# A change to a kernel

A Trainium2 kernel in Tile. Each change is traced through the code before it is run; then its result is given, and at the end why.

## The inputs

From the reference program:

~~~python
kernel_name = 'mk_recurrent_d1_jaxref_r4_1ce301'
~~~

The reference program's inputs, by name, type and shape:

~~~text
L0_attn_x: float32 [2, 2048, 256]
L0_attn_W_qkv: float32 [768, 256]
L0_attn_W_proj: float32 [256, 256]
L0_attn_b_proj: float32 [256]
L0_attn_ln_gamma: float32 [256]
L0_attn_ln_beta: float32 [256]
L0_attn_spatial_centers: float32 [256, 2]
L0_ffn_wqkv: float32 [2, 256, 1536]
L0_ffn_q_scale: float32 [2, 64]
L0_ffn_k_scale: float32 [2, 64]
L0_ffn_wo: float32 [2, 512, 256]
L0_ffn_ln_g: float32 [2, 256]
L0_ffn_ln_b: float32 [2, 256]
L0_ffn_w1: float32 [2, 256, 1364]
L0_ffn_b1: float32 [2, 1364]
L0_ffn_w2: float32 [2, 682, 256]
L0_ffn_b2: float32 [2, 256]
~~~

## The kernel

This version passes the check below.

~~~python
from contextlib import ExitStack
import numpy as np
import concourse.bass as bass
import concourse.tile as tile
from concourse import mybir
from concourse._compat import with_exitstack
from concourse.bass_isa import ReduceOp
from concourse.masks import make_identity
F32 = mybir.dt.float32
AF = mybir.ActivationFunctionType
ALU = mybir.AluOpType
AX = mybir.AxisListType
PSUM = bass.MemoryType.PSUM
B, N, D = 2, 2048, 256
P = 128
NT = N // P
CH = 512
NCH = N // CH
TPC = CH // P
EPS = 1e-5
NG, GH, HD, HP = 4, 4, 16, 32
NC_SP = 256
DEPTH, H2, HD2, INNER = 2, 8, 64, 512
HID = 682
NM = (HID + P - 1) // P
MASKED = -1e30
@with_exitstack
def gated_recurrent_kernel(ctx: ExitStack, tc: tile.TileContext, t: dict, out: bass.AP):
    nc = tc.nc
    xf = t["x"].rearrange("b n d -> (b n) d")
    x_ch = xf.rearrange("(c t p) d -> c p t d", t=TPC, p=P)
    out_ch = out.rearrange("b n d -> (b n) d").rearrange("(c t p) d -> c p t d", t=TPC, p=P)
    const = ctx.enter_context(tc.tile_pool(name="const", bufs=1))
    wpool = ctx.enter_context(tc.tile_pool(name="wpool", bufs=1))
    ident = const.tile([P, P], F32, name="ident")
    make_identity(nc, ident)
    eps_t = const.tile([P, 1], F32, name="eps_t")
    nc.gpsimd.memset(eps_t, EPS)
    mean_w = const.tile([P, P], F32, name="mean_w")
    nc.gpsimd.memset(mean_w, 1.0 / D)
    vecs = const.tile([P, DEPTH, 2 * NM + 6], F32, name="vecs")
    nc.scalar.dma_start(vecs, t["vecs"])
    b2_row = const.tile([P, D], F32, name="b2_row")
    nc.scalar.dma_start(b2_row, t["b2"][DEPTH - 1 : DEPTH, :].to_broadcast([P, D]))
    xA = [const.tile([P, 2, N + 1], F32, name=f"xA{b}") for b in range(B)]
    for b in range(B):
        nc.gpsimd.memset(xA[b][:, :, 0:1], 0.0)
    s_all = const.tile([P, B * NT, D], F32, name="s_all")
    with tc.tile_pool(name="ln", bufs=2) as lp, tc.tile_pool(name="ln1", bufs=1) as lp1, tc.tile_pool(
        name="ln_ps", bufs=4, space=PSUM
    ) as lps:
        gam = lp1.tile([P, D], F32, name="gam")
        nc.scalar.dma_start(gam, t["ln_gamma"][None, :].to_broadcast([P, D]))
        bet = lp1.tile([P, D], F32, name="bet")
        nc.scalar.dma_start(bet, t["ln_beta"][None, :].to_broadcast([P, D]))
        bpr = lp1.tile([P, D], F32, name="bpr")
        nc.scalar.dma_start(bpr, t["b_proj"][None, :].to_broadcast([P, D]))
        nc.vector.tensor_add(bet, bet, bpr)
        def stats(src, c, tag):
            mv = lp.tile([P, TPC, 2], F32, tag=f"mv{tag}", name=f"mv{tag}_{c}")
            for i in range(TPC):
                st = lp.tile([P, 6], F32, tag=f"st{tag}", name=f"st{tag}_{c}_{i}", bufs=4)
                nc.vector.bn_stats(st, src[:, i, :])
                nc.vector.bn_aggr(mv[:, i, :], st)
            rs = lp.tile([P, TPC], F32, tag=f"rs{tag}", name=f"rs{tag}_{c}")
            nc.scalar.activation(rs, mv[:, :, 1], AF.Sqrt, bias=eps_t)
            nc.vector.reciprocal(rs, rs)
            return mv, rs
        for c in range(B * NCH):
            b, cc = divmod(c, NCH)
            xt = lp.tile([P, TPC, D], F32, tag="xt", name=f"xt_{c}", bufs=3)
            nc.sync.dma_start(xt, x_ch[c])
            mv, rs = stats(xt, c, "a")
            xn = lp.tile([P, TPC, D], F32, tag="xn", name=f"xn_{c}")
            for i in range(TPC):
                nc.vector.tensor_scalar(
                    xn[:, i, :], xt[:, i, :], mv[:, i, 0:1], rs[:, i : i + 1], ALU.subtract, ALU.mult
                )
            for k in range(2):
                pt = lps.tile([P, CH], F32, tag="pt", name=f"pt_{c}_{k}")
                for i in range(TPC):
                    nc.tensor.transpose(pt[:, i * P : (i + 1) * P], xn[:, i, k * P : (k + 1) * P], ident)
                nc.scalar.copy(xA[b][:, k, 1 + cc * CH : 1 + (cc + 1) * CH], pt)
            mv, rs = stats(xn, c, "b")
            sl = s_all[:, c * TPC : (c + 1) * TPC, :]
            for i in range(TPC):
                nc.vector.tensor_scalar(
                    sl[:, i, :], xn[:, i, :], mv[:, i, 0:1], rs[:, i : i + 1], ALU.subtract, ALU.mult
                )
            nc.gpsimd.tensor_mul(sl, sl, gam[:, None, :].to_broadcast([P, TPC, D]))
            nc.gpsimd.tensor_add(sl, sl, bet[:, None, :].to_broadcast([P, TPC, D]))
    global_attention(tc, t, xA, s_all, ident)
    ffn_branch(tc, t, wpool, xA, s_all, ident, eps_t, mean_w, vecs, b2_row, x_ch, out_ch)
def spatial_bias(tc, t, pool):
    nc = tc.nc
    bias = pool.tile([P, 2, NC_SP], F32, name="bias")
    bias_last = pool.tile([1, NC_SP], F32, name="bias_last")
    with tc.tile_pool(name="sb", bufs=1) as sp:
        cb = sp.tile([P, NC_SP, 2], F32, name="cb")
        nc.sync.dma_start(
            cb.rearrange("p n c -> p (n c)"),
            t["centers"].rearrange("n c -> (n c)")[None, :].to_broadcast([P, 2 * NC_SP]),
        )
        cp = sp.tile([P, 3, 2], F32, name="cp")
        nc.gpsimd.memset(cp, 0.0)
        nc.sync.dma_start(cp[1:P, 0, :], t["centers"][0 : P - 1, :])
        nc.sync.dma_start(cp[:, 1, :], t["centers"][P - 1 : 2 * P - 1, :])
        nc.sync.dma_start(cp[0:1, 2, :], t["centers"][2 * P - 1 : 2 * P, :])
        dy = sp.tile([P, NC_SP], F32, name="dy")
        for kt in range(3):
            rows = P if kt < 2 else 1
            d = bias[:, kt, :] if kt < 2 else bias_last
            nc.vector.tensor_scalar(d, cb[:rows, :, 0], cp[:rows, kt, 0:1], None, ALU.subtract)
            nc.vector.tensor_mul(d, d, d)
            nc.vector.tensor_scalar(dy[:rows], cb[:rows, :, 1], cp[:rows, kt, 1:2], None, ALU.subtract)
            nc.vector.tensor_mul(dy[:rows], dy[:rows], dy[:rows])
            nc.vector.tensor_add(d, d, dy[:rows])
            nc.scalar.activation(d, d, AF.Sqrt)
        nc.vector.memset(bias[0:1, 0, :], 0.0)
        mx = sp.tile([P, 1], F32, name="mx")
        nc.vector.tensor_reduce(mx, bias.rearrange("p k n -> p (k n)"), AX.X, ALU.max)
        mx1 = sp.tile([1, 1], F32, name="mx1")
        nc.vector.tensor_reduce(mx1, bias_last, AX.X, ALU.max)
        nc.vector.tensor_max(mx[0:1], mx[0:1], mx1)
        mxa = sp.tile([P, 1], F32, name="mxa")
        nc.gpsimd.partition_all_reduce(mxa, mx, P, ReduceOp.max)
        on = sp.tile([P, 1], F32, name="on")
        nc.vector.tensor_scalar(on, mxa, 1e-6, -0.1, ALU.is_gt, ALU.mult)
        co = sp.tile([P, 1], F32, name="co")
        nc.vector.tensor_scalar_max(co, mxa, 1e-6)
        nc.vector.reciprocal(co, co)
        nc.vector.tensor_mul(co, co, on)
        nc.vector.tensor_scalar_mul(bias, bias, co)
        nc.vector.tensor_scalar_mul(bias_last, bias_last, co[0:1])
    return bias, bias_last
def global_attention(tc, t, xA, s_all, ident):
    nc = tc.nc
    with ExitStack() as ctx:
        cp = ctx.enter_context(tc.tile_pool(name="ga_c", bufs=1))
        bias, bias_last = spatial_bias(tc, t, cp)
        p2 = ctx.enter_context(tc.tile_pool(name="ga_2", bufs=2))
        ps_s = ctx.enter_context(tc.tile_pool(name="ps_s", bufs=2, space=PSUM))
        ps_m = ctx.enter_context(tc.tile_pool(name="ps_m", bufs=2, space=PSUM))
        ps_o = ctx.enter_context(tc.tile_pool(name="ps_o", bufs=1, space=PSUM))
        ps_x = ctx.enter_context(tc.tile_pool(name="ps_x", bufs=1, space=PSUM))
        w = {}
        for n in ("wq", "wk", "wv"):
            w[n] = cp.tile([P, 2, NG * P], F32, name=n)
            nc.scalar.dma_start(w[n], t[n])
        wp = cp.tile([P, NG, D], F32, name="wp")
        nc.scalar.dma_start(wp, t["wp"])
        ones = cp.tile([P, 2 * P + 1], F32, name="ones")
        nc.scalar.dma_start(ones, t["ones"])
        sel, ones_row, ones_col = ones[:, :P], ones[:, P : 2 * P], ones[:, 2 * P :]
        negm = [cp.tile([P, TPC * GH, HP], F32, name=f"negm{i}") for i in range(2)]
        for m in negm:
            nc.gpsimd.memset(m, 0.0)
        def prep(b, g):
            gs = slice(g * P, (g + 1) * P)
            qT = p2.tile([P, N], F32, tag="qT", name=f"qT_{b}_{g}")
            kT = p2.tile([P, N], F32, tag="kT", name=f"kT_{b}_{g}")
            v = p2.tile([P, NT, P], F32, tag="v", name=f"v_{b}_{g}")
            for c in range(NCH):
                cs = slice(c * CH, (c + 1) * CH)
                for n, dst in (("wq", qT), ("wk", kT)):
                    ps = ps_m.tile([P, CH], F32, tag="m", name=f"pp_{b}_{g}_{c}_{n}")
                    for k in range(2):
                        nc.tensor.matmul(
                            ps, w[n][:, k, gs], xA[b][:, k, 1 + c * CH : 1 + (c + 1) * CH],
                            start=(k == 0), stop=(k == 1),
                        )
                    if n == "wq":
                        nc.scalar.activation(dst[:, cs], ps, AF.Copy, scale=HD ** -0.5)
                    else:
                        nc.scalar.activation(dst[:, cs], ps, AF.Identity, bias=ones_col)
                ps = ps_m.tile([P, TPC, P], F32, tag="m", name=f"pv_{b}_{g}_{c}")
                for i in range(TPC):
                    at = 1 + c * CH + i * P
                    for k in range(2):
                        nc.tensor.matmul(
                            ps[:, i, :], xA[b][:, k, at : at + P], w["wv"][:, k, gs],
                            start=(k == 0), stop=(k == 1),
                        )
                nc.vector.tensor_add(
                    v[:, c * TPC : (c + 1) * TPC, :], ps, ones_row[:, None, :].to_broadcast([P, TPC, P])
                )
            return qT, kT, v
        def max_steps(u, qT, kT):
            b, g, qc = u
            name = f"{b}_{g}_{qc}"
            mx = p2.tile([P, TPC * GH, NCH], F32, tag="mx", name=f"mx_{name}")
            res = {}
            def group(i, c):
                for j in range(GH):
                    rows = slice(j * HP, (j + 1) * HP)
                    ps = ps_m.tile([P, CH], F32, tag="m", name=f"pm_{name}_{i}_{c}_{j}")
                    at = qc * CH + i * P
                    nc.tensor.matmul(
                        ps, qT[rows, at : at + P], kT[rows, c * CH : (c + 1) * CH], start=True, stop=True
                    )
                    nc.vector.tensor_reduce(mx[:, i * GH + j, c : c + 1], ps, AX.X, ALU.max)
            def last():
                nm = negm[(g * NCH + qc) % 2]
                nc.vector.tensor_reduce(nm[:, :, HD : HD + 1], mx, AX.X, ALU.max, negate=True)
                ps = ps_x.tile([P, CH], F32, tag="x", name=f"pn_{name}")
                for i in range(TPC):
                    nc.tensor.transpose(
                        ps[:, i * P : (i + 1) * P],
                        nm[:, i * GH : (i + 1) * GH, :].rearrange("p j d -> p (j d)"),
                        ident,
                    )
                qa = p2.tile([P, CH], F32, tag="qa", name=f"qa_{name}")
                nc.vector.tensor_add(qa, qT[:, qc * CH : (qc + 1) * CH], ps)
                res["qa"] = qa
            steps = [(lambda i=i, c=c: group(i, c)) for i in range(TPC) for c in range(NCH)]
            return steps, last, res
        def attend(u, qa, kT, v, others, last):
            b, g, qc = u
            name = f"{b}_{g}_{qc}"
            po = ps_o.tile([P, CH], F32, tag="o", name=f"po_{name}")
            def weighted(kt, pr):
                for j in range(GH):
                    nc.tensor.matmul(
                        po[j * HP : (j + 1) * HP, :], v[:, kt, j * HP : (j + 1) * HP], pr[j // 2][:, j % 2, :],
                        start=(kt == 0), stop=(kt == NT - 1),
                    )
            before = None
            for kt in range(NT):
                pr = []
                for h in range(2):
                    ps = ps_s.tile([P, 2, CH], F32, tag="s", name=f"ps_{name}_{kt}_{h}")
                    for jj in range(2):
                        rows = slice((2 * h + jj) * HP, (2 * h + jj + 1) * HP)
                        nc.tensor.matmul(
                            ps[:, jj, :], kT[rows, kt * P : (kt + 1) * P], qa[rows, :], start=True, stop=True
                        )
                    if qc == 0 and kt < 3:
                        bt = bias[:, kt, :] if kt < 2 else bias_last
                        n = bt.shape[0]
                        sl = ps[:n, :, 1 : 1 + NC_SP]
                        nc.vector.tensor_add(sl, sl, bt[:, None, :].to_broadcast([n, 2, NC_SP]))
                    e = p2.tile([P, 2, CH], F32, tag="e", name=f"e_{name}_{kt}_{h}", bufs=5)
                    nc.scalar.activation(e, ps, AF.Exp)
                    pr.append(e)
                if before is not None:
                    weighted(*before)
                before = (kt, pr)
                for _ in range(2 if kt < 4 else 1):
                    if others:
                        others.pop(0)()
                if not others and last is not None:
                    last()
                    last = None
            weighted(*before)
            o = p2.tile([P, CH], F32, tag="o", name=f"o_{name}")
            nc.scalar.copy(o, po)
            pd = ps_x.tile([P, CH], F32, tag="x", name=f"pd_{name}")
            nc.tensor.matmul(pd, sel, o, start=True, stop=True)
            rd = p2.tile([P, CH], F32, tag="rd", name=f"rd_{name}")
            nc.vector.reciprocal(rd, pd)
            nc.gpsimd.tensor_mul(o, o, rd)
            for i in range(0, TPC, 2):
                px = ps_x.tile([P, 2, D], F32, tag="x", name=f"px_{name}_{i}")
                for ii in range(2):
                    nc.tensor.matmul(
                        px[:, ii, :], o[:, (i + ii) * P : (i + ii + 1) * P], wp[:, g, :], start=True, stop=True
                    )
                at = b * NT + qc * TPC + i
                nc.vector.tensor_add(s_all[:, at : at + 2, :], s_all[:, at : at + 2, :], px)
        units = [(b, g, qc) for b in range(B) for g in range(NG) for qc in range(NCH)]
        qkv = prep(0, 0)
        steps, last, res = max_steps(units[0], qkv[0], qkv[1])
        for f in steps:
            f()
        last()
        for n, u in enumerate(units):
            qa, cur = res["qa"], qkv
            steps, last = [], None
            if n + 1 < len(units):
                nxt = units[n + 1]
                if nxt[2] == 0:
                    qkv = prep(nxt[0], nxt[1])
                steps, last, res = max_steps(nxt, qkv[0], qkv[1])
            attend(u, qa, cur[1], cur[2], steps, last)
def ffn_branch(tc, t, wpool, xA, s_all, ident, eps_t, mean_w, vecs, b2_row, x_ch, out_ch):
    nc = tc.nc
    with ExitStack() as ctx:
        cp = ctx.enter_context(tc.tile_pool(name="ff_c", bufs=1))
        ps_b = ctx.enter_context(tc.tile_pool(name="ps_b", bufs=3, space=PSUM))
        ps_1 = ctx.enter_context(tc.tile_pool(name="ps_1", bufs=2, space=PSUM))
        mask = cp.tile([P, 2 * P], F32, name="mask")
        nc.gpsimd.memset(mask, 0.0)
        nc.gpsimd.affine_select(
            out=mask[:, :P], in_=mask[:, :P], compare_op=ALU.is_ge, fill=MASKED, base=0,
            pattern=[[1, P]], channel_multiplier=-1,
        )
        nc.gpsimd.affine_select(
            out=mask[:, P:], in_=mask[:, P:], compare_op=ALU.is_ge, fill=MASKED, base=0,
            pattern=[[-1, P]], channel_multiplier=1,
        )
        def load_layer(l):
            W = {}
            W["qkv"] = wpool.tile([P, 2, 3 * INNER], F32, tag="wqkv", name=f"wqkv_{l}")
            for k in range(2):
                nc.sync.dma_start(W["qkv"][:, k, :], t["wqkv"][l, k * P : (k + 1) * P, :])
            W["tc"] = cp.tile([P, NT, 2, HD2], F32, tag="tcos", name=f"tcos_{l}")
            nc.sync.dma_start(W["tc"], t["rot"][:, 0])
            W["ts"] = cp.tile([P, NT, 2, HD2], F32, tag="tsin", name=f"tsin_{l}")
            nc.sync.dma_start(W["ts"], t["rot"][:, 1])
            sc = cp.tile([P, 2, 2, HD2], F32, tag="sc", name=f"sc_{l}")
            hf = HD2 // 2
            for i, n in enumerate(("q_scale", "k_scale")):
                row = t[n][l : l + 1, :]
                nc.sync.dma_start(sc[:, 0, i, :], row.to_broadcast([P, HD2]))
                nc.sync.dma_start(sc[:, 1, i, :hf], row[:, hf:].to_broadcast([P, hf]))
                nc.sync.dma_start(sc[:, 1, i, hf:], row[:, :hf].to_broadcast([P, hf]))
            for i, n in enumerate(("tc", "ts")):
                nc.gpsimd.tensor_mul(
                    W[n].rearrange("p t q d -> p t (q d)"), W[n].rearrange("p t q d -> p t (q d)"),
                    sc[:, i].rearrange("p q d -> p (q d)")[:, None, :].to_broadcast([P, NT, 2 * HD2]),
                )
            W["o"] = wpool.tile([P, INNER // P, D], F32, tag="wo", name=f"wo_{l}")
            nc.sync.dma_start(W["o"], t["wo"][l].rearrange("(c p) n -> p c n", p=P))
            W["1"] = wpool.tile([P, 2, 2 * HID], F32, tag="w1", name=f"w1_{l}")
            for k in range(2):
                nc.sync.dma_start(W["1"][:, k, :], t["w1"][l, k * P : (k + 1) * P, :])
            W["2"] = wpool.tile([P, NM, D], F32, tag="w2", name=f"w2_{l}")
            full = HID // P
            nc.sync.dma_start(
                W["2"][:, :full, :], t["w2"][l, : full * P, :].rearrange("(m p) n -> p m n", p=P)
            )
            nc.sync.dma_start(W["2"][: HID - full * P, full, :], t["w2"][l, full * P :, :])
            return W
        def residual(pool, b, cc, add):
            at = 1 + cc * CH
            held = None
            for k in range(2):
                whole = k == 0 or cc == NCH - 1
                n = CH if whole else CH - 1
                ps, col = add(k)
                x = xA[b][:, k, at : at + CH]
                if not whole:
                    held = pool.tile([P, 1], F32, tag="held", name=f"held_{b}_{cc}")
                    nc.vector.scalar_tensor_tensor(held, ps[:, n:], col, x[:, n:], ALU.add, ALU.add)
                nc.vector.scalar_tensor_tensor(x[:, :n], ps[:, :n], col, x[:, :n], ALU.add, ALU.add)
            return held
        def release(b, cc, held):
            if held is not None:
                nc.vector.tensor_copy(xA[b][:, 1, cc * CH : cc * CH + 1], held)
        def attention(l, b, W, pool):
            held = None
            kv = {}
            for cc in range(NCH):
                nm = f"{l}_{b}_{cc}"
                ss = pool.tile([P, TPC, 2 * H2], F32, tag="ss", name=f"ss_{nm}")
                rots = []
                for i in range(TPC):
                    ti = cc * TPC + i
                    pqk = ps_b.tile([P, 2, INNER], F32, tag="b", name=f"pqk_{nm}_{i}")
                    pv = ps_1.tile([P, INNER], F32, tag="1", name=f"pv_{nm}_{i}")
                    for n in range(3):
                        dst = pqk[:, n, :] if n < 2 else pv
                        for k in range(2):
                            at = ti * P + (1 if k == 0 else 0)
                            nc.tensor.matmul(
                                dst, xA[b][:, k, at : at + P], W["qkv"][:, k, n * INNER : (n + 1) * INNER],
                                start=(k == 0), stop=(k == 1),
                            )
                    v = pool.tile([P, INNER], F32, tag="v", name=f"v_{nm}_{i}", bufs=6)
                    nc.scalar.copy(v, pv)
                    tmp = pool.tile([P, 2 * INNER], F32, tag="tmp", name=f"sq_{nm}_{i}")
                    nc.scalar.activation(tmp, pqk.rearrange("p q d -> p (q d)"), AF.Square)
                    nc.vector.tensor_reduce(
                        ss[:, i, :], tmp.rearrange("p (h d) -> p h d", d=HD2), AX.X, ALU.add
                    )
                    rot = pool.tile([P, 2, H2, HD2], F32, tag="rot", name=f"rot_{nm}_{i}", bufs=5)
                    swp = pool.tile([P, 2, H2, HD2], F32, tag="tmp", name=f"swp_{nm}_{i}")
                    src = pqk.rearrange("p q (h d) -> p q h d", d=HD2)
                    hf = HD2 // 2
                    tcs, tsn = W["tc"][:, ti, :, None, :], W["ts"][:, ti, :, None, :]
                    nc.vector.tensor_mul(rot, src, tcs.to_broadcast([P, 2, H2, HD2]))
                    nc.vector.tensor_mul(
                        swp[..., :hf], src[..., hf:], tsn[..., :hf].to_broadcast([P, 2, H2, hf])
                    )
                    nc.vector.tensor_mul(
                        swp[..., hf:], src[..., :hf], tsn[..., hf:].to_broadcast([P, 2, H2, hf])
                    )
                    nc.gpsimd.tensor_add(rot, rot, swp)
                    rots.append(rot)
                    kv[ti] = [v, None]
                release(b, cc, held)
                rn = pool.tile([P, TPC, 2 * H2], F32, tag="rn", name=f"rn_{nm}")
                nc.vector.tensor_scalar_max(rn, ss, 1e-24)
                nc.scalar.activation(rn, rn, AF.Sqrt)
                nc.vector.reciprocal(rn, rn)
                oT = pool.tile([P, INNER // P, CH], F32, tag="oT", name=f"oT_{nm}", bufs=1)
                for i in range(TPC):
                    window(l, b, cc, i, rots[i], rn[:, i, :], kv, oT, pool)
                def add(k):
                    ps = ps_1.tile([P, CH], F32, tag="1", name=f"px_{nm}_{k}")
                    for c in range(INNER // P):
                        nc.tensor.matmul(
                            ps, W["o"][:, c, k * P : (k + 1) * P], oT[:, c, :],
                            start=(c == 0), stop=(c == INNER // P - 1),
                        )
                    return ps, 0.0
                held = residual(pool, b, cc, add)
        def window(l, b, cc, i, rot, rn, kv, oT, pool):
            nm = f"{l}_{b}_{cc}_{i}"
            wi = cc * TPC + i
            rv = rot.rearrange("p q h d -> p (q h) d")
            nc.gpsimd.tensor_mul(rv, rv, rn[:, :, None].to_broadcast([P, 2 * H2, HD2]))
            rf = rot.rearrange("p q h d -> p (q h d)")
            pt = ps_b.tile([P, 8, P], F32, tag="b", name=f"pt_{nm}")
            for c in range(8):
                nc.tensor.transpose(pt[:, c, :], rf[:, c * P : (c + 1) * P], ident)
            qT = pool.tile([P, 4, P], F32, tag="qT", name=f"qT_{nm}")
            nc.scalar.copy(qT, pt[:, :4, :])
            kT = pool.tile([P, 4, P], F32, tag="kT", name=f"kT_{nm}", bufs=3)
            nc.scalar.copy(kT, pt[:, 4:, :])
            kv[wi][1] = kT
            parts = (0, 1) if wi > 0 else (1,)
            lo = parts[0] * P
            keys = {1: kv[wi]}
            if wi > 0:
                keys[0] = kv[wi - 1]
            nw = 2 * P - lo
            mx = pool.tile([P, H2], F32, tag="wmx", name=f"wmx_{nm}")
            ls = pool.tile([P, H2], F32, tag="wls", name=f"wls_{nm}")
            pTs = []
            for hb in range(2):
                ps = ps_b.tile([P, 4, 2 * P], F32, tag="b", name=f"ps_{nm}_{hb}")
                for hh in range(4):
                    h = 4 * hb + hh
                    rows = slice((h % 2) * HD2, (h % 2 + 1) * HD2)
                    slot = (hh % 2) * 2 + hh // 2
                    for pa in parts:
                        nc.tensor.matmul(
                            ps[:, slot, pa * P : (pa + 1) * P], qT[rows, h // 2, :], keys[pa][1][rows, h // 2, :],
                            start=True, stop=True,
                        )
                sm = pool.tile([P, 4, 2 * P], F32, tag="sm", name=f"sm_{nm}_{hb}")
                nc.vector.tensor_add(
                    sm[:, :, lo:], ps[:, :, lo:], mask[:, None, lo:].to_broadcast([P, 4, nw])
                )
                nc.vector.tensor_reduce(mx[:, 4 * hb : 4 * hb + 4], sm[:, :, lo:], AX.X, ALU.max, negate=True)
                for slot in range(4):
                    at = 4 * hb + slot
                    nc.scalar.activation(
                        sm[:, slot, lo:], sm[:, slot, lo:], AF.Exp,
                        bias=mx[:, at : at + 1], accum_out=ls[:, at : at + 1],
                    )
                pp = ps_b.tile([P, 8, P], F32, tag="b", name=f"pp_{nm}_{hb}")
                for slot in range(4):
                    for pa in parts:
                        nc.tensor.transpose(pp[:, 2 * slot + pa, :], sm[:, slot, pa * P : (pa + 1) * P], ident)
                pT = pool.tile([P, 4, 2, P], F32, tag="pT", name=f"pT_{nm}_{hb}")
                p4 = pp.rearrange("p (s a) n -> p s a n", a=2)
                if hb == 0:
                    nc.vector.tensor_copy(pT[:, :, parts[0] :, :], p4[:, :, parts[0] :, :])
                else:
                    nc.scalar.copy(pT[:, :, parts[0] :, :], p4[:, :, parts[0] :, :])
                pTs.append(pT)
            nc.vector.reciprocal(ls, ls)
            po = ps_1.tile([P, H2, HD2], F32, tag="1", name=f"po_{nm}")
            for hb in range(2):
                for slot in range(4):
                    h = 4 * hb + (slot % 2) * 2 + slot // 2
                    for pa in parts:
                        nc.tensor.matmul(
                            po[:, 4 * hb + slot, :], pTs[hb][:, slot, pa, :],
                            keys[pa][0][:, h * HD2 : (h + 1) * HD2],
                            start=(pa == parts[0]), stop=(pa == parts[-1]),
                        )
            o = pool.tile([P, 2, 2, 2, HD2], F32, tag="o", name=f"o_{nm}")
            for hb in range(2):
                nc.vector.tensor_mul(
                    o[:, hb].rearrange("p a c d -> p c a d"),
                    po[:, 4 * hb : 4 * hb + 4, :].rearrange("p (c a) d -> p c a d", c=2),
                    ls[:, 4 * hb : 4 * hb + 4].rearrange("p (c a) -> p c a", c=2)[..., None].to_broadcast(
                        [P, 2, 2, HD2]
                    ),
                )
            of = o.rearrange("p x a c d -> p (x a c d)")
            pq = ps_1.tile([P, 4, P], F32, tag="1", name=f"pq_{nm}")
            for c in range(4):
                nc.tensor.transpose(pq[:, c, :], of[:, c * P : (c + 1) * P], ident)
            nc.scalar.copy(oT[:, :, i * P : (i + 1) * P], pq)
        def ffn(l, b, W, pool):
            final = l == DEPTH - 1
            held = None
            for cc in range(NCH):
                nm = f"f{l}_{b}_{cc}"
                if final:
                    xt = pool.tile([P, TPC, D], F32, tag="xt", name=f"x_{nm}")
                    nc.sync.dma_start(xt, x_ch[b * NCH + cc])
                hs = [xA[b][:, k, cc * CH + 1 - k : (cc + 1) * CH + 1 - k] for k in range(2)]
                pm = ps_1.tile([P, CH], F32, tag="1", name=f"pm_{nm}")
                for k in range(2):
                    nc.tensor.matmul(pm, mean_w, hs[k], start=(k == 0), stop=(k == 1))
                hc = pool.tile([P, 2, CH], F32, tag="hc", name=f"hc_{nm}")
                for k in range(2):
                    nc.vector.tensor_sub(hc[:, k, :], hs[k], pm)
                if not final:
                    release(b, cc, held)
                sq = pool.tile([P, 2, CH], F32, tag="sq", name=f"sq_{nm}")
                nc.scalar.activation(sq, hc, AF.Square)
                pw = ps_1.tile([P, CH], F32, tag="1", name=f"pw_{nm}")
                for k in range(2):
                    nc.tensor.matmul(pw, mean_w, sq[:, k, :], start=(k == 0), stop=(k == 1))
                rs = pool.tile([P, CH], F32, tag="rs", name=f"rs_{nm}")
                nc.scalar.activation(rs, pw, AF.Sqrt, bias=eps_t)
                nc.vector.reciprocal(rs, rs)
                V = vecs[:, l, :]
                for k in range(2):
                    c0 = 2 * NM + k
                    nc.vector.tensor_mul(hc[:, k, :], hc[:, k, :], rs)
                    nc.vector.tensor_scalar(
                        hc[:, k, :], hc[:, k, :], V[:, c0 : c0 + 1], V[:, c0 + 2 : c0 + 3], ALU.mult, ALU.add
                    )
                u = pool.tile([P, NM, CH], F32, tag="u", name=f"u_{nm}")
                for m in range(NM):
                    mw = min(P, HID - m * P)
                    pg = ps_b.tile([P, 2, CH], F32, tag="b", name=f"pg_{nm}_{m}")
                    for n in range(2):
                        at = n * HID + m * P
                        for k in range(2):
                            nc.tensor.matmul(
                                pg[:mw, n, :], W["1"][:, k, at : at + mw], hc[:, k, :],
                                start=(k == 0), stop=(k == 1),
                            )
                    gl = pool.tile([P, CH], F32, tag="gl", name=f"gl_{nm}_{m}")
                    nc.scalar.activation(gl[:mw], pg[:mw, 1, :], AF.Gelu, bias=V[:mw, NM + m : NM + m + 1])
                    nc.vector.scalar_tensor_tensor(
                        u[:mw, m, :], pg[:mw, 0, :], V[:mw, m : m + 1], gl[:mw], ALU.add, ALU.mult
                    )
                if not final:
                    def add(k):
                        ps = ps_1.tile([P, CH], F32, tag="1", name=f"py_{nm}_{k}")
                        for m in range(NM):
                            mw = min(P, HID - m * P)
                            nc.tensor.matmul(
                                ps, W["2"][:mw, m, k * P : (k + 1) * P], u[:mw, m, :],
                                start=(m == 0), stop=(m == NM - 1),
                            )
                        c0 = 2 * NM + 4 + k
                        return ps, V[:, c0 : c0 + 1]
                    held = residual(pool, b, cc, add)
                    continue
                y = pool.tile([P, TPC, D], F32, tag="y", name=f"y_{nm}")
                for i in range(TPC):
                    ts = slice(i * P, (i + 1) * P)
                    ps = ps_1.tile([P, D], F32, tag="1", name=f"pz_{nm}_{i}")
                    for m in range(NM):
                        mw = min(P, HID - m * P)
                        nc.tensor.matmul(
                            ps, u[:mw, m, ts], W["2"][:mw, m, :], start=(m == 0), stop=False
                        )
                    for k in range(2):
                        at = 1 + cc * CH + i * P
                        nc.tensor.matmul(
                            ps[:, k * P : (k + 1) * P], xA[b][:, k, at : at + P], ident,
                            start=False, stop=(k == 1),
                        )
                    nc.vector.tensor_add(y[:, i, :], ps, b2_row)
                nc.scalar.activation(y, y, AF.Silu)
                at = (b * NCH + cc) * TPC
                nc.gpsimd.tensor_mul(y, y, s_all[:, at : at + TPC, :])
                nc.gpsimd.tensor_add(y, y, xt)
                nc.sync.dma_start(out_ch[b * NCH + cc], y)
        for l in range(DEPTH):
            W = load_layer(l)
            with tc.tile_pool(name=f"at{l}", bufs=2) as pool:
                for b in range(B):
                    attention(l, b, W, pool)
            with tc.tile_pool(name=f"ff{l}", bufs=2) as pool:
                for b in range(B):
                    ffn(l, b, W, pool)
def _padded_heads(w):
    wt = np.zeros((D, NG * GH, HP), w.dtype)
    wt[:, :, :HD] = w.T.reshape(D, NG * GH, HD)
    return np.ascontiguousarray(wt.reshape(2, P, NG * P).transpose(1, 0, 2))
def _rotary_tables():
    f = np.float32
    half = np.arange(0, HD2, 2, dtype=f)
    inv = (f(1.0) / np.power(f(10000.0), half / f(HD2))).astype(f)
    pos = np.arange(N, dtype=f)
    fr = pos[:, None] * inv[None, :]
    cos, sin = np.cos(fr), np.sin(fr)
    base = (half + f(0.4 * HD2)) / f(1.4 * HD2)
    scale = np.power(base[None, :], ((pos - f(N // 2)) / f(64.0))[:, None]).astype(f)
    tab = np.empty((2, N, 2, HD2), f)
    for i, (c, s) in enumerate(((cos * scale * f(8.0), sin * scale * f(8.0)), (cos / scale, sin / scale))):
        tab[0, :, i] = np.concatenate([c, c], -1)
        tab[1, :, i] = np.concatenate([-s, s], -1)
    return np.ascontiguousarray(tab.reshape(2, NT, P, 2, HD2).transpose(2, 0, 1, 3, 4))
def _ones():
    one = np.zeros((P, 2 * P + 1), np.float32)
    rows = np.arange(P)
    mark = rows % HP == HD
    one[:, :P] = mark[:, None] & (rows[:, None] // HP == rows[None, :] // HP)
    one[:, P : 2 * P] = mark[None, :]
    one[:, 2 * P] = mark
    return one
def _layout(i):
    f = {k: np.ascontiguousarray(v) for k, v in i.items()}
    wqkv = f["L0_attn_W_qkv"]
    wp = np.zeros((NG * GH, HP, D), np.float32)
    wp[:, :HD] = f["L0_attn_W_proj"].T.reshape(NG * GH, HD, D)
    vecs = np.zeros((P, DEPTH, 2 * NM + 6), np.float32)
    for l in range(DEPTH):
        for n in range(2):
            col = np.zeros(NM * P, np.float32)
            col[:HID] = f["L0_ffn_b1"][l, n * HID : (n + 1) * HID]
            vecs[:, l, n * NM : (n + 1) * NM] = col.reshape(NM, P).T
        for n, name in enumerate(("L0_ffn_ln_g", "L0_ffn_ln_b", "L0_ffn_b2")):
            vecs[:, l, 2 * NM + 2 * n : 2 * NM + 2 * n + 2] = f[name][l].reshape(2, P).T
    return {
        "x": f["L0_attn_x"],
        "wq": _padded_heads(wqkv[:D]),
        "wk": _padded_heads(wqkv[D : 2 * D]),
        "wv": _padded_heads(wqkv[2 * D :]),
        "wp": np.ascontiguousarray(wp.reshape(NG, P, D).transpose(1, 0, 2)),
        "b_proj": f["L0_attn_b_proj"],
        "ln_gamma": f["L0_attn_ln_gamma"],
        "ln_beta": f["L0_attn_ln_beta"],
        "centers": f["L0_attn_spatial_centers"],
        "ones": _ones(),
        "rot": _rotary_tables(),
        "vecs": vecs,
        "wqkv": f["L0_ffn_wqkv"],
        "q_scale": f["L0_ffn_q_scale"],
        "k_scale": f["L0_ffn_k_scale"],
        "wo": f["L0_ffn_wo"],
        "w1": f["L0_ffn_w1"],
        "w2": f["L0_ffn_w2"],
        "b2": f["L0_ffn_b2"],
    }
def kernel(**inputs):
    import concourse.bacc as _bacc
    from concourse.bass_utils import run_bass_kernel_spmd as _run
    nc = _bacc.Bacc("TRN2", target_bir_lowering=False, num_devices=1)
    arrays, args = {}, {}
    for name, a in _layout(inputs).items():
        arrays[f"in_{name}_dram"] = a
        args[name] = nc.dram_tensor(
            f"in_{name}_dram", a.shape, mybir.dt.from_np(a.dtype), kind="ExternalInput"
        ).ap()
    out = nc.dram_tensor("out_0_dram", (B, N, D), F32, kind="ExternalOutput").ap()
    with tile.TileContext(nc) as tc:
        gated_recurrent_kernel(tc, args, out)
    r = _run(nc, [arrays], core_ids=[0])
    return r.results[0]["out_0_dram"]
~~~

## The check

Each version is built for the chip and then run in the instruction-level simulator with its race detector on. The run must end, and the outputs must be finite and agree with the reference within bounds. A version can fail by a data race, a semaphore race, a deadlock, NaN or inf, wrong values, a read of memory that it has not written, or a refusal by the build. The simulator fills memory that was never written with NaN and refuses most reads of bytes that still belong to an earlier tile. Tile gives a tile its slot at its first write; tiles of one tag take their slots in the order in which the code first writes them, while other ready work may be reordered; a deadlock over slots is found when the kernel is built.

## Change 1, to the kernel above

~~~diff
--- before.py
+++ after.py
@@ -31,7 +31,6 @@
     x_ch = xf.rearrange("(c t p) d -> c p t d", t=TPC, p=P)
     out_ch = out.rearrange("b n d -> (b n) d").rearrange("(c t p) d -> c p t d", t=TPC, p=P)
     const = ctx.enter_context(tc.tile_pool(name="const", bufs=1))
-    wpool = ctx.enter_context(tc.tile_pool(name="wpool", bufs=1))
     ident = const.tile([P, P], F32, name="ident")
     make_identity(nc, ident)
     eps_t = const.tile([P, 1], F32, name="eps_t")
@@ -90,7 +89,7 @@
             nc.gpsimd.tensor_mul(sl, sl, gam[:, None, :].to_broadcast([P, TPC, D]))
             nc.gpsimd.tensor_add(sl, sl, bet[:, None, :].to_broadcast([P, TPC, D]))
     global_attention(tc, t, xA, s_all, ident)
-    ffn_branch(tc, t, wpool, xA, s_all, ident, eps_t, mean_w, vecs, b2_row, x_ch, out_ch)
+    ffn_branch(tc, t, xA, s_all, ident, eps_t, mean_w, vecs, b2_row, x_ch, out_ch)
 def spatial_bias(tc, t, pool):
     nc = tc.nc
     bias = pool.tile([P, 2, NC_SP], F32, name="bias")
@@ -133,16 +132,16 @@
         nc.vector.tensor_scalar_mul(bias, bias, co)
         nc.vector.tensor_scalar_mul(bias_last, bias_last, co[0:1])
     return bias, bias_last
+PATTERN = "P1 P0 S2 S1 P3 S0 S1 S2 P3 S3 P2 P1 P0 V V X S0 P2 S3".split()
+LEAD = 4
+NB = 7
 def global_attention(tc, t, xA, s_all, ident):
     nc = tc.nc
     with ExitStack() as ctx:
         cp = ctx.enter_context(tc.tile_pool(name="ga_c", bufs=1))
         bias, bias_last = spatial_bias(tc, t, cp)
         p2 = ctx.enter_context(tc.tile_pool(name="ga_2", bufs=2))
-        ps_s = ctx.enter_context(tc.tile_pool(name="ps_s", bufs=2, space=PSUM))
-        ps_m = ctx.enter_context(tc.tile_pool(name="ps_m", bufs=2, space=PSUM))
-        ps_o = ctx.enter_context(tc.tile_pool(name="ps_o", bufs=1, space=PSUM))
-        ps_x = ctx.enter_context(tc.tile_pool(name="ps_x", bufs=1, space=PSUM))
+        psr = ctx.enter_context(tc.tile_pool(name="ps_r", bufs=1, space=PSUM))
         w = {}
         for n in ("wq", "wk", "wv"):
             w[n] = cp.tile([P, 2, NG * P], F32, name=n)
@@ -151,141 +150,203 @@
         nc.scalar.dma_start(wp, t["wp"])
         ones = cp.tile([P, 2 * P + 1], F32, name="ones")
         nc.scalar.dma_start(ones, t["ones"])
-        sel, ones_row, ones_col = ones[:, :P], ones[:, P : 2 * P], ones[:, 2 * P :]
+        ones_row, ones_col = ones[:, P : 2 * P], ones[:, 2 * P :]
         negm = [cp.tile([P, TPC * GH, HP], F32, name=f"negm{i}") for i in range(2)]
         for m in negm:
             nc.gpsimd.memset(m, 0.0)
-        def prep(b, g):
-            gs = slice(g * P, (g + 1) * P)
-            qT = p2.tile([P, N], F32, tag="qT", name=f"qT_{b}_{g}")
-            kT = p2.tile([P, N], F32, tag="kT", name=f"kT_{b}_{g}")
-            v = p2.tile([P, NT, P], F32, tag="v", name=f"v_{b}_{g}")
-            for c in range(NCH):
-                cs = slice(c * CH, (c + 1) * CH)
-                for n, dst in (("wq", qT), ("wk", kT)):
-                    ps = ps_m.tile([P, CH], F32, tag="m", name=f"pp_{b}_{g}_{c}_{n}")
-                    for k in range(2):
-                        nc.tensor.matmul(
-                            ps, w[n][:, k, gs], xA[b][:, k, 1 + c * CH : 1 + (c + 1) * CH],
-                            start=(k == 0), stop=(k == 1),
-                        )
-                    if n == "wq":
-                        nc.scalar.activation(dst[:, cs], ps, AF.Copy, scale=HD ** -0.5)
-                    else:
-                        nc.scalar.activation(dst[:, cs], ps, AF.Identity, bias=ones_col)
-                ps = ps_m.tile([P, TPC, P], F32, tag="m", name=f"pv_{b}_{g}_{c}")
-                for i in range(TPC):
-                    at = 1 + c * CH + i * P
-                    for k in range(2):
-                        nc.tensor.matmul(
-                            ps[:, i, :], xA[b][:, k, at : at + P], w["wv"][:, k, gs],
-                            start=(k == 0), stop=(k == 1),
-                        )
-                nc.vector.tensor_add(
-                    v[:, c * TPC : (c + 1) * TPC, :], ps, ones_row[:, None, :].to_broadcast([P, TPC, P])
-                )
-            return qT, kT, v
-        def max_steps(u, qT, kT):
-            b, g, qc = u
-            name = f"{b}_{g}_{qc}"
-            mx = p2.tile([P, TPC * GH, NCH], F32, tag="mx", name=f"mx_{name}")
-            res = {}
-            def group(i, c):
-                for j in range(GH):
-                    rows = slice(j * HP, (j + 1) * HP)
-                    ps = ps_m.tile([P, CH], F32, tag="m", name=f"pm_{name}_{i}_{c}_{j}")
-                    at = qc * CH + i * P
+        ctx.enter_context(tc.manual_schedule())
+        units = [(b, g, qc) for b in range(B) for g in range(NG) for qc in range(NCH)]
+        groups = [(b, g) for b in range(B) for g in range(NG)]
+        turn = [0]
+        def bank(name, shape=(P, CH)):
+            turn[0] += 1
+            return psr.tile(list(shape), F32, tag=f"r{turn[0] % NB}", name=name)
+        qkv = {}
+        def open_group(gi):
+            b, g = groups[gi]
+            qkv[gi] = (
+                p2.tile([P, N], F32, tag="qT", name=f"qT_{b}_{g}"),
+                p2.tile([P, N], F32, tag="kT", name=f"kT_{b}_{g}"),
+                p2.tile([P, NT, P], F32, tag="v", name=f"v_{b}_{g}"),
+            )
+        def prep_qk(gi, n, c):
+            b, g = groups[gi]
+            dst = qkv[gi][0 if n == "wq" else 1][:, c * CH : (c + 1) * CH]
+            ps = bank(f"pp_{b}_{g}_{c}_{n}")
+            for k in range(2):
+                nc.tensor.matmul(
+                    ps, w[n][:, k, g * P : (g + 1) * P], xA[b][:, k, 1 + c * CH : 1 + (c + 1) * CH],
+                    start=(k == 0), stop=(k == 1),
+                )
+            if n == "wq":
+                nc.scalar.activation(dst, ps, AF.Copy, scale=HD ** -0.5)
+            else:
+                nc.scalar.activation(dst, ps, AF.Identity, bias=ones_col)
+        def prep_v(gi, c):
+            b, g = groups[gi]
+            ps = bank(f"pv_{b}_{g}_{c}", (P, TPC, P))
+            for i in range(TPC):
+                at = 1 + c * CH + i * P
+                for k in range(2):
                     nc.tensor.matmul(
-                        ps, qT[rows, at : at + P], kT[rows, c * CH : (c + 1) * CH], start=True, stop=True
+                        ps[:, i, :], xA[b][:, k, at : at + P], w["wv"][:, k, g * P : (g + 1) * P],
+                        start=(k == 0), stop=(k == 1),
                     )
-                    nc.vector.tensor_reduce(mx[:, i * GH + j, c : c + 1], ps, AX.X, ALU.max)
-            def last():
-                nm = negm[(g * NCH + qc) % 2]
-                nc.vector.tensor_reduce(nm[:, :, HD : HD + 1], mx, AX.X, ALU.max, negate=True)
-                ps = ps_x.tile([P, CH], F32, tag="x", name=f"pn_{name}")
-                for i in range(TPC):
-                    nc.tensor.transpose(
-                        ps[:, i * P : (i + 1) * P],
-                        nm[:, i * GH : (i + 1) * GH, :].rearrange("p j d -> p (j d)"),
-                        ident,
-                    )
-                qa = p2.tile([P, CH], F32, tag="qa", name=f"qa_{name}")
-                nc.vector.tensor_add(qa, qT[:, qc * CH : (qc + 1) * CH], ps)
-                res["qa"] = qa
-            steps = [(lambda i=i, c=c: group(i, c)) for i in range(TPC) for c in range(NCH)]
-            return steps, last, res
-        def attend(u, qa, kT, v, others, last):
-            b, g, qc = u
-            name = f"{b}_{g}_{qc}"
-            po = ps_o.tile([P, CH], F32, tag="o", name=f"po_{name}")
-            def weighted(kt, pr):
-                for j in range(GH):
-                    nc.tensor.matmul(
-                        po[j * HP : (j + 1) * HP, :], v[:, kt, j * HP : (j + 1) * HP], pr[j // 2][:, j % 2, :],
-                        start=(kt == 0), stop=(kt == NT - 1),
-                    )
-            before = None
-            for kt in range(NT):
-                pr = []
-                for h in range(2):
-                    ps = ps_s.tile([P, 2, CH], F32, tag="s", name=f"ps_{name}_{kt}_{h}")
-                    for jj in range(2):
-                        rows = slice((2 * h + jj) * HP, (2 * h + jj + 1) * HP)
-                        nc.tensor.matmul(
-                            ps[:, jj, :], kT[rows, kt * P : (kt + 1) * P], qa[rows, :], start=True, stop=True
-                        )
-                    if qc == 0 and kt < 3:
-                        bt = bias[:, kt, :] if kt < 2 else bias_last
-                        n = bt.shape[0]
-                        sl = ps[:n, :, 1 : 1 + NC_SP]
-                        nc.vector.tensor_add(sl, sl, bt[:, None, :].to_broadcast([n, 2, NC_SP]))
-                    e = p2.tile([P, 2, CH], F32, tag="e", name=f"e_{name}_{kt}_{h}", bufs=5)
-                    nc.scalar.activation(e, ps, AF.Exp)
-                    pr.append(e)
-                if before is not None:
-                    weighted(*before)
-                before = (kt, pr)
-                for _ in range(2 if kt < 4 else 1):
-                    if others:
-                        others.pop(0)()
-                if not others and last is not None:
-                    last()
-                    last = None
-            weighted(*before)
-            o = p2.tile([P, CH], F32, tag="o", name=f"o_{name}")
-            nc.scalar.copy(o, po)
-            pd = ps_x.tile([P, CH], F32, tag="x", name=f"pd_{name}")
-            nc.tensor.matmul(pd, sel, o, start=True, stop=True)
-            rd = p2.tile([P, CH], F32, tag="rd", name=f"rd_{name}")
-            nc.vector.reciprocal(rd, pd)
-            nc.gpsimd.tensor_mul(o, o, rd)
-            for i in range(0, TPC, 2):
-                px = ps_x.tile([P, 2, D], F32, tag="x", name=f"px_{name}_{i}")
-                for ii in range(2):
-                    nc.tensor.matmul(
-                        px[:, ii, :], o[:, (i + ii) * P : (i + ii + 1) * P], wp[:, g, :], start=True, stop=True
-                    )
-                at = b * NT + qc * TPC + i
-                nc.vector.tensor_add(s_all[:, at : at + 2, :], s_all[:, at : at + 2, :], px)
-        units = [(b, g, qc) for b in range(B) for g in range(NG) for qc in range(NCH)]
-        qkv = prep(0, 0)
-        steps, last, res = max_steps(units[0], qkv[0], qkv[1])
-        for f in steps:
+            nc.vector.tensor_add(
+                qkv[gi][2][:, c * TPC : (c + 1) * TPC, :], ps, ones_row[:, None, :].to_broadcast([P, TPC, P])
+            )
+        def prep_pieces(gi):
+            return (
+                [lambda: open_group(gi)]
+                + [(lambda c=c: prep_qk(gi, "wk", c)) for c in range(NCH)]
+                + [(lambda c=c: prep_qk(gi, "wq", c)) for c in range(NCH)]
+                + [(lambda c=c: prep_v(gi, c)) for c in range(NCH)]
+            )
+        mxs, qas = {}, {}
+        taken = [0] * GH
+        def max_piece(j):
+            n, at = divmod(taken[j], TPC * NCH)
+            if n >= len(units):
+                return
+            taken[j] += 1
+            i, c = divmod(at, NCH)
+            b, g, qc = units[n]
+            qT, kT, _ = qkv[b * NG + g]
+            if n not in mxs:
+                mxs[n] = p2.tile([P, TPC * GH, NCH], F32, tag="mx", name=f"mx_{n}")
+            rows = slice(j * HP, (j + 1) * HP)
+            ps = bank(f"pm_{n}_{i}_{c}_{j}")
+            q0 = qc * CH + i * P
+            nc.tensor.matmul(
+                ps, qT[rows, q0 : q0 + P], kT[rows, c * CH : (c + 1) * CH], start=True, stop=True
+            )
+            nc.vector.tensor_reduce(mxs[n][:, i * GH + j, c : c + 1], ps, AX.X, ALU.max)
+            if all(x >= (n + 1) * TPC * NCH for x in taken):
+                nc.vector.tensor_reduce(negm[n % 2][:, :, HD : HD + 1], mxs[n], AX.X, ALU.max, negate=True)
+                others.insert(0, lambda: augment(n))
+        def augment(n):
+            b, g, qc = units[n]
+            nm = negm[n % 2]
+            ps = bank(f"pn_{n}")
+            for i in range(TPC):
+                nc.tensor.transpose(
+                    ps[:, i * P : (i + 1) * P],
+                    nm[:, i * GH : (i + 1) * GH, :].rearrange("p j d -> p (j d)"),
+                    ident,
+                )
+            qas[n] = p2.tile([P, CH], F32, tag="qa", name=f"qa_{n}")
+            nc.vector.tensor_add(qas[n], qkv[b * NG + g][0][:, qc * CH : (qc + 1) * CH], ps)
+        es = {}
+        scored = [0] * GH
+        summed = [0]
+        pos = {}
+        def score_piece(j):
+            n, kt = divmod(scored[j], NT)
+            if n >= len(units):
+                return
+            scored[j] += 1
+            b, g, qc = units[n]
+            kT = qkv[b * NG + g][1]
+            rows = slice(j * HP, (j + 1) * HP)
+            ps = bank(f"ps_{n}_{kt}_{j}")
+            nc.tensor.matmul(ps, kT[rows, kt * P : (kt + 1) * P], qas[n][rows, :], start=True, stop=True)
+            if qc == 0 and kt < 3:
+                bt = bias[:, kt, :] if kt < 2 else bias_last
+                m = bt.shape[0]
+                nc.vector.tensor_add(ps[:m, 1 : 1 + NC_SP], ps[:m, 1 : 1 + NC_SP], bt)
+            e = p2.tile([P, CH], F32, tag="e", name=f"e_{n}_{kt}_{j}", bufs=18)
+            nc.scalar.activation(e, ps, AF.Exp)
+            es[n, kt, j] = e
+        def sum_piece():
+            n, kt = divmod(summed[0] - 2, NT)
+            summed[0] += 1
+            if n < 0 or n >= len(units):
+                return
+            b, g, qc = units[n]
+            v = qkv[b * NG + g][2]
+            if kt == 0:
+                pos[n] = psr.tile([P, CH], F32, tag="o", name=f"po_{n}")
+            for j in range(GH):
+                nc.tensor.matmul(
+                    pos[n][j * HP : (j + 1) * HP, :], v[:, kt, j * HP : (j + 1) * HP], es.pop((n, kt, j)),
+                    start=(kt == 0), stop=(kt == NT - 1),
+                )
+            if kt == NT - 1:
+                o = p2.tile([P, CH], F32, tag="o", name=f"o_{n}")
+                after.append(lambda: evacuate(n, o))
+        def evacuate(n, o):
+            nc.scalar.copy(o, pos.pop(n))
+            others.insert(0, lambda: sums(n, o))
+        def sums(n, o):
+            ps = bank(f"pd_{n}", (P, TPC, P))
+            for i in range(TPC):
+                nc.tensor.transpose(ps[:, i, :], o[:, i * P : (i + 1) * P], ident)
+            rd = p2.tile([P, TPC, GH, 1], F32, tag="rd", name=f"rd_{n}")
+            nc.vector.reciprocal(
+                rd, ps.rearrange("p i (j d) -> p i j d", d=HP)[:, :, :, HD : HD + 1]
+            )
+            rb = p2.tile([P, TPC, GH, HP], F32, tag="rb", name=f"rb_{n}", bufs=1)
+            nc.gpsimd.tensor_copy(rb, rd.to_broadcast([P, TPC, GH, HP]))
+            others.insert(0, lambda: normalize(n, o, rb))
+        def normalize(n, o, rb):
+            ps = bank(f"pr_{n}")
+            for i in range(TPC):
+                nc.tensor.transpose(
+                    ps[:, i * P : (i + 1) * P], rb[:, i].rearrange("p j d -> p (j d)"), ident
+                )
+            nc.vector.tensor_mul(o, o, ps)
+            others[:0] = [lambda: project(n, o, 0), lambda: project(n, o, 2)]
+        def project(n, o, i):
+            b, g, qc = units[n]
+            ps = bank(f"px_{n}_{i}", (P, 2, D))
+            for ii in range(2):
+                nc.tensor.matmul(
+                    ps[:, ii, :], o[:, (i + ii) * P : (i + ii + 1) * P], wp[:, g, :], start=True, stop=True
+                )
+            at = b * NT + qc * TPC + i
+            nc.vector.tensor_add(s_all[:, at : at + 2, :], s_all[:, at : at + 2, :], ps)
+        others, after = [], []
+        for f in prep_pieces(0):
             f()
-        last()
-        for n, u in enumerate(units):
-            qa, cur = res["qa"], qkv
-            steps, last = [], None
-            if n + 1 < len(units):
-                nxt = units[n + 1]
-                if nxt[2] == 0:
-                    qkv = prep(nxt[0], nxt[1])
-                steps, last, res = max_steps(nxt, qkv[0], qkv[1])
-            attend(u, qa, cur[1], cur[2], steps, last)
-def ffn_branch(tc, t, wpool, xA, s_all, ident, eps_t, mean_w, vecs, b2_row, x_ch, out_ch):
+        for _ in range(TPC * NCH + LEAD):
+            for j in range(GH):
+                max_piece(j)
+        while others:
+            others.pop(0)()
+        periods = len(units) * NT // 2 + 1
+        prep_from = {}
+        for n, (b, g, qc) in enumerate(units):
+            gi = b * NG + g
+            if qc == 0 and gi + 1 < len(groups):
+                prep_from[n * NT // 2 + 5] = gi + 1
+        prep = []
+        for t2 in range(periods + 4):
+            if t2 in prep_from:
+                prep = prep_pieces(prep_from[t2])
+                prep.pop(0)()
+            for f in after:
+                f()
+            after.clear()
+            for op in PATTERN:
+                if op[0] == "P":
+                    max_piece(int(op[1]))
+                elif op[0] == "S":
+                    score_piece(int(op[1]))
+                elif op == "V":
+                    sum_piece()
+                elif others:
+                    others.pop(0)()
+                elif prep:
+                    prep.pop(0)()
+        for f in after:
+            f()
+        while others:
+            others.pop(0)()
+def ffn_branch(tc, t, xA, s_all, ident, eps_t, mean_w, vecs, b2_row, x_ch, out_ch):
     nc = tc.nc
     with ExitStack() as ctx:
         cp = ctx.enter_context(tc.tile_pool(name="ff_c", bufs=1))
+        wpool = ctx.enter_context(tc.tile_pool(name="wpool", bufs=1))
         ps_b = ctx.enter_context(tc.tile_pool(name="ps_b", bufs=3, space=PSUM))
         ps_1 = ctx.enter_context(tc.tile_pool(name="ps_1", bufs=2, space=PSUM))
         mask = cp.tile([P, 2 * P], F32, name="mask")
~~~

### Trace

1. The hunks in order.
- H1: `wpool` is no longer opened in the outer kernel. H2: `ffn_branch` loses that argument.
- H3: adds `PATTERN`, `LEAD = 4`, `NB = 7`. Four PSUM pools become one, `ps_r`, bufs=1.
- H4: drops `sel`, enters `tc.manual_schedule()`, and adds `bank()` over tags r1..r6, r0. `prep` becomes pieces over qT/kT/v. `max_piece` and `augment` touch mx, negm and qa. `score_piece` uses tag e with 18 bufs. `sum_piece` uses PSUM tag o.
- H4 also adds `evacuate`, `sums`, `normalize` and `project`, which touch o, rd, rb and s_all, and then the driver loops.
- H4, at its end: `wpool` is opened inside `ffn_branch`.

2. PSUM space. `f"r{turn[0] % NB}"` gives 7 tags and `tag="o"` one more, each with one buffer. Shapes (P,512), (P,4,128) and (P,2,256) are all 2048 bytes. That makes 8 banks, exactly the eight present, with ln_ps closed earlier. It fits.

3. SBUF. In attention, e goes from 5×4096 = 20480 to 18×2048 = 36864 bytes and rb adds 2048. rd shrinks, and wpool (12288+4096+10912+6144 = 33440) leaves. The net is smaller. In the FFN phase the same wpool bytes stand beside the same pools as before. Its weights are first written by `load_layer`, after the pool opens, and no earlier reader exists.

4. Period counts. `PATTERN` holds P0..P3 twice each, S0..S3 twice each, V twice and X once. A unit of 16 kt therefore takes 8 periods. With 32 units, `periods` = 257 and the loop runs t2 = 0..260.
Scores in period t have indices 2t and 2t+1. Sums have indices 2t-2 and 2t-1. At t=0 the sums see -2 and -1; `divmod(-2, 16)` = (-1, 14) and `n < 0` returns. At t=1 they take kt 0 and 1, whose `es` were written in period 0 for every j. The pops therefore find their keys.

5. Can the e slots run out? Before the V entries a period makes 6 new e tiles (S2 S1 S0 S1 S2 S3) on top of 8 left over, 14 live. The two V entries consume 8, and two more S follow. The peak of 14 is under 18. The tile 18 positions back has had its last reader issued, so no slot wait points forward.

6. Maxima. After the lead, `taken` = 20 for each j: unit 0 complete plus 4 of unit 1. The trigger `all(x >= (n + 1) * TPC * NCH ...)` fires once for n=0, at j=3 of round 16, and `while others` runs `augment(0)` before any score.
In the loop `taken` is 20+2t at the start of period t, so unit n+1 completes at the end of period 8n+5, on the closing P2. Every multiple of 16 is reached by even steps, so all four j cross in the same period. All 64 columns of mx are written by (i*4+j, c) before the reduce.

7. Does `augment` arrive in time? It is inserted at the front after X in period 8n+5 and popped by X in period 8n+6. The first score of unit n+1 is in period 8n+8. Could the tail of an earlier unit overtake it? Unit n's last sum has index 16n+15 = 2t-1, so t = 8n+8. `evacuate` runs at the start of 8n+9. X then does sums at 8n+9, normalize at 8n+10, and project at 8n+11 and 8n+12. The next augment falls at 8n+14. There is no overlap.
qa has two buffers: qas[n+1] is written at 8n+6, and qas[n-1] was last read at 8n-1. negm[n%2] is rewritten two units later, long after its transposes.

8. PSUM tag o has one buffer. po of unit n+1 is first written by V in period 8n+9. `for f in after` runs `nc.scalar.copy(o, pos.pop(n))` at the start of that same period, before it. The reader precedes the new writer in order, so no slot cycle forms.
The four j outputs sit in different 32-partition quadrants. The Trainium skill's PSUM page clears bits per bank × quadrant, so each j's `start` leaves the other three alone.

9. Group prefetch. `prep_from` opens group gi+1 at 32gi+5. Group gi-1's last score is in period 32gi-1 and its last v read in 32gi, so both buffers of each tag suffice.
X periods left over after the tails and augments, relative to 32gi, are: wk at 5, 7, 8, 13; wq at 15, 16, 21, 23; v at 24, 29, 31, 32. The needs are as follows. Maxima of the new group start where 20+2t = 64gi+64, at +22, and need all four kT chunks and qT chunk 0: ready at 13 and 15. qT chunk 1 is needed at +30 and chunks 2 and 3 later still, all done by 23. v chunk 0 is needed at +33 and was written at 24. v chunk 3 is needed at +39 and was written at 32. The list is empty before the next open at +37, so reassigning `prep` drops nothing.

10. Ring banks. Every piece that calls `bank()` finishes its reads of that bank within the same function, so at reuse seven allocations later the old accesses are all earlier in order. Within any seven allocations in a row, scores of different row tiles take different banks. This keeps them clear of the hazard that page names for two row tiles in one bank; a reuse also waits on the exp or reduce that read the old tile.

11. New normalisation. `ps[:, i, :]` is o transposed, query on partitions and (j d) on columns. Column HD=16 of each head is the sum, because `ones_row` puts 1 there in v. It is a sum of exponentials, as `sel` gathered before. rd is [P,4,4,1], rb repeats it over 32 columns, and its transpose gives the reciprocal at row (j d), column i*128+q, matching o's index.
`tensor_copy(rb, ...)` on GpSimd has only SBUF operands. `tensor_mul(o, o, ps)` has one PSUM input, on VectorE. Rows 17..31 of o are zero times a finite number, which avoids any 0/0. rb has one buffer and is read by `normalize` one period after it is written.

12. The bias add is now `[m,256]` on `ps[:m, 1:257]` with `bt` of the same shape, for kt<3 and qc==0, on each of the four j. That covers the same queries and heads as the pair form. It is fp32, so PSUM's 4-byte write rule holds.

13. The end. Unit 31's last sum is at t=256. Evacuate and the four X pieces take 257..260 and fit the `periods + 4` trips; a final `while others` catches any leftover. Scores and maxima beyond unit 31 return at `n >= len(units)`. In the closures, `n`, `o`, `rb` and `gi` are function locals, and `c=c` is bound, so no late binding picks a wrong unit.

14. `manual_schedule()` itself is not printed. Under written order every wait found above points backward on all queues, so a cycle would need an order different from the text. It is entered last in the ExitStack and so leaves before the pools close; FFN code is outside it.

15. Weighing: no fault was met. The riskiest new access is the single-buffer `po`, closed by `evacuate` running before the period's first V. Next is the v prefetch, closed by v0 at +24 against +33. What remains uncertain is the unseen scheduling call and the broadcast on `rd`. The forecast is a pass.

Verdict before the run: it passes the check (chance of passing: 88 in 100).

### Result

The version passed the check. It also gave the right result on a Trainium2 chip.

## Why change 1 passed

A near version produced NaN or inf:

~~~text
NonfiniteError: pd_0_1540 has 2048 nan elements, 100%
~~~

From that version to this one:

~~~diff
--- before.py
+++ after.py
@@ -274,6 +274,8 @@
             if kt == NT - 1:
                 o = p2.tile([P, CH], F32, tag="o", name=f"o_{n}")
-                after.append(lambda: nc.scalar.copy(o, pos.pop(n)))
-                others[:0] = [lambda: sums(n, o)]
+                after.append(lambda: evacuate(n, o))
+        def evacuate(n, o):
+            nc.scalar.copy(o, pos.pop(n))
+            others.insert(0, lambda: sums(n, o))
         def sums(n, o):
             ps = bank(f"pd_{n}", (P, TPC, P))
~~~

The order most easily broken is the write of `o` before `sums` transposes it. With `PATTERN` holding `V V X`, the second V of period 8n+8 issues the last matmul of unit n, and X comes next. In this version that V only appends `evacuate` to `after`. The loop runs it at the start of period 8n+9. It issues `nc.scalar.copy(o, pos.pop(n))`, and only then does `others.insert(0, lambda: sums(n, o))` offer `sums` to X.

The near version put `sums` into `others` inside `sum_piece` while the copy still waited in `after`. The X of the same period then transposed an `o` that nothing had written; for unit 0 that is period 8. The check's stated NaN fill passes through the transposes into `pd_0`. Its 2048 elements likely are the reciprocal's strided input, 128 × 4 × 4, all NaN.

The deciding rule comes from the code and the check's text: the reader must follow the writer in written order, since Tile orders accesses as written and cannot supply a later write. The near version on a chip is not run.

The trace in hindsight. The forecast was right. Step 7 decided it: last sum at 8n+8, `evacuate` at the start of 8n+9, `sums` at that period's X, which is the order the near version broke. It stated this order without raising the one-period-early `sums` as a suspicion, and step 15 ranked the single `po` buffer above it. The recount agrees: 257 periods, a peak of 14 live e tiles, v chunk 0 at +24 against +33, and the tail in 257 to 260. Step 14 rested on the unprinted `manual_schedule()`; the pass settles that doubt for the build and simulator, and the right chip result supports it. The broadcast of `rd` left open in step 15 is settled too.

To carry over. When a hand-written software pipeline defers work through several queues, check for each deferred reader that its writer has already been issued when the reader can first be popped, including a pop later in the same period.
